# A change to a kernel

A Trainium2 kernel in raw Bass. Each change is traced through the code before it is run; then its result is given, and at the end why.

## The inputs

From the reference program:

~~~python
kernel_name = 'mk_decoder_postln_d2_seqx_r4_0848f8'
~~~

The reference program's inputs, by name, type and shape:

~~~text
x: float32 [4, 512, 256]
ctx_1024: float32 [4, 512, 256]
mask_BxSxS2_ik0: int32 [4, 512, 512]
L0_attn_W_qkv: float32 [256, 3072]
L0_attn_W_out: float32 [1024, 256]
L0_attn_b_out: float32 [256]
L0_xattn_Wq: float32 [256, 256]
L0_xattn_bq: float32 [256]
L0_xattn_Wk: float32 [256, 256]
L0_xattn_bk: float32 [256]
L0_xattn_Wv: float32 [256, 256]
L0_xattn_bv: float32 [256]
L0_xattn_rel_pos_emb: float32 [255, 16]
L0_ffn_gate_w: float32 [8, 256]
L0_ffn_w1: float32 [8, 1024, 256]
L0_ffn_w2: float32 [8, 256, 1024]
L0_ffn_w3: float32 [8, 1024, 256]
L1_attn_norm_w: float32 [4, 256]
L1_attn_W_in: float32 [4, 1024, 256]
L1_attn_conv_w: float32 [4, 512, 4]
L1_attn_conv_b: float32 [4, 512]
L1_attn_W_x: float32 [4, 96, 512]
L1_attn_W_dt: float32 [4, 512, 64]
L1_attn_b_dt: float32 [4, 512]
L1_attn_A_log: float32 [4, 512, 16]
L1_attn_D: float32 [4, 512]
L1_attn_W_out: float32 [4, 256, 512]
L1_xattn_qkv_w: float32 [768, 256]
L1_xattn_qkv_b: float32 [768]
L1_xattn_sa_out_w: float32 [256, 256]
L1_xattn_sa_out_b: float32 [256]
L1_xattn_in_proj_w: float32 [768, 256]
L1_xattn_in_proj_b: float32 [768]
L1_xattn_mha_out_w: float32 [256, 256]
L1_xattn_mha_out_b: float32 [256]
L1_xattn_lin1_w: float32 [1024, 256]
L1_xattn_lin1_b: float32 [1024]
L1_xattn_lin2_w: float32 [256, 1024]
L1_xattn_lin2_b: float32 [256]
L1_xattn_ln1_g: float32 [256]
L1_xattn_ln1_b: float32 [256]
L1_xattn_ln2_g: float32 [256]
L1_xattn_ln2_b: float32 [256]
L1_xattn_ln3_g: float32 [256]
L1_xattn_ln3_b: float32 [256]
L1_ffn_w_gate: float32 [1024, 256]
L1_ffn_w_up: float32 [1024, 256]
L1_ffn_w_down: float32 [256, 1024]
~~~

## The kernel

This version passes the check below. Parts that the changes do not touch are left out, as marked.

~~~python
import math
from contextlib import ExitStack
import concourse.bass as bass
from concourse import mybir
F32 = mybir.dt.float32
BF16 = mybir.dt.bfloat16
I32 = mybir.dt.int32
ALU = mybir.AluOpType
ACT = mybir.ActivationFunctionType
AX = mybir.AxisListType
P = 128
EXPERT = 6144
# ... lines 13 to 28 left out
class Count:
    def __init__(self, n, p, starts=None, order=None):
# ... lines 31 to 33 left out
        at, self.at = 4 * p, {}
        for r, q, g in order or [(r, q, p) for r in range(2) for q in range(2)]:
            for u in range(g, g + size[g]):
                self.at[r, q, u] = at + u - g
            at += size[g]
        assert at == 4 * n
    def one(self, b, u):
        return b * self.p + u
    def __call__(self, b, u):
        return self.one(b, u) if u < self.p else self.at[b.r, b.p, u]
# ... lines 44 to 78 left out
M_CW, M_CB, M_DTB, M_D, M_NW, M_A, M_N = 0, 16, 20, 24, 28, 30, 94
# ... lines 80 to 82 left out
def decoder(nc, d, out):
    B, S, D = d["x"].shape
    T = S // P
    KC = D // P
    NL = 4
    DI = 512
    NS = 16
    F = 1024
    FC = F // P
    NE = 8
    CI = DI // P
    with ExitStack() as ctx:
        def sb(name, shape, dt=F32):
            return ctx.enter_context(nc.sbuf_tensor(name, shape, dt))
        def sem(name):
            return ctx.enter_context(nc.semaphore(name))
        PS = ctx.enter_context(nc.psum_tensor("PS", [P, 8, 512], F32))
        ident = sb("ident", [P, P])
        ones = sb("ones", [P, P])
# ... lines 102 to 105 left out
        mcol = sb("mcol", [P, NL, M_N])
        gateW = sb("gateW", [P, KC, NE])
        wgu = sb("wgu", [P, KC, 2 * F], BF16)
        wdn = sb("wdn", [P, FC, D], BF16)
        wred = sb("wred", [P, 4])
        wmean = sb("wmean", [P, 4])
# ... lines 112 to 166 left out
        AR = sb("AR", [P, ARENA])
        class Arena:
            def __init__(self, at):
                self.at = at
            def __call__(self, shape, dt=F32):
# ... lines 172 to 176 left out
                v = AR[0:shape[0], self.at:self.at + words]
                if dt != F32:
                    v = v.bitcast(dt)
                self.at += words
                assert self.at <= ARENA, self.at
# ... lines 182 to 188 left out
        def wv(at, kc, n):
            return AR[:, at:at + kc * n].rearrange("p (c n) -> p c n", c=kc)
# ... lines 191 to 200 left out
        b_kT_at = ar.at
# ... lines 202 to 204 left out
        assert ar.at <= 33552
# ... lines 206 to 211 left out
        a_V = ar([P, T, F])
# ... lines 213 to 222 left out
        x_T = ar([P, KC, P])
# ... lines 224 to 228 left out
        mWin, mWx, mWdt, dgc = wv(0, KC, 2 * DI), wv(2048, CI, P), AR[0:64, 2560:3072], wv(3072, 16, P)
        ar = Arena(5120)
        m_xi = ar([P, CI, 515])
        m_t = ar([P, CI, 512])
# ... lines 233 to 235 left out
        mWout = ar([P, CI, D])
# ... lines 237 to 243 left out
        m_sz = [ar([P, CI, 512]) for k in range(2)]
        m_xc = ar([P, CI, 512])
        m_dl = [ar([P, CI, 512]) for k in range(2)]
        m_du = [ar([P, CI, 512]) for k in range(2)]
        assert ar.at == 34316
# ... lines 249 to 252 left out
        dgd = ar([P, CI, P])
# ... lines 254 to 257 left out
        assert ar.at <= 15884
# ... lines 259 to 268 left out
        at_probs = ar.at
# ... lines 270 to 272 left out
        at_xt = ar.at
# ... lines 274 to 279 left out
        f_h = e_pT0.rearrange("p a c n -> p (a c n)").rearrange("p (k n) -> p k n", k=4)
        ar = Arena(at_probs + 4096)
        f_hT = ar([P, 4, FC, P], BF16)
        ar = Arena(19980)
        f_q = [ar([P, T, D]) for p in range(2)]
        f_xT = [ar([P, KC, 512], BF16) for p in range(2)]
        f_sg = ar([P, 2, 512])
        c_x = lambda b: first_x[b.p] if b.r == 0 else e_R[b.p]
        ctx_b = lambda b: first_c[b.p] if b.r == 0 else s_kT[b.p].rearrange("p c n -> p (c n)").rearrange("p (t n) -> p t n", t=T)
        ld_const = sem("ld_const")
        ld_x = sem("ld_x")
        ld_msk = sem("ld_msk")
        ld_a = sem("ld_a")
        ld_b = sem("ld_b")
        ld_raw = sem("ld_raw")
        ld_ex = [sem(f"ld_ex{k}") for k in range(3)]
        ld_tok = [sem(f"ld_tok{k}") for k in range(3)]
        st_y = [sem(f"st_y{k}") for k in range(3)]
        st_x1, zeroed, scattered = sem("st_x1"), sem("zeroed"), sem("scattered")
        ld_x1, ld_cb, gathered = sem("ld_x1"), [sem(f"ld_cb{p}") for p in range(2)], [sem(f"gathered{k}") for k in range(4)]
        st_x2, ld_x2, ld_rep = sem("st_x2"), [sem(f"ld_x2{p}") for p in range(2)], sem("ld_rep")
        st_c, ld_c = sem("st_c"), [sem(f"ld_c{k}") for k in range(4)]
        ld_wdt = sem("ld_wdt")
        top_ok, rank_ps, slot_ok, lists, places = (sem("top_ok"), sem("rank_ps"), sem("slot_ok"),
                                            sem("lists"), sem("places"))
        q_rnd, wred_ok = sem("q_rnd"), sem("wred_ok")
        x_tp, x_tv, x_gu, x_si, x_hd, x_o, x_ev = (sem("x_tp"), sem("x_tv"), sem("x_gu"), sem("x_si"),
                                                   sem("x_hd"), sem("x_o"), sem("x_ev"))
        ld_e = sem("ld_e")
        ld_win = sem("ld_win")
        ld_wx = sem("ld_wx")
        ld_wo = sem("ld_wo")
# ... lines 312 to 318 stand in the diff
        dve_own_e = sem("dve_own_e")
        dve_own_x = sem("dve_own_x")
        act_own_x = sem("act_own_x")
        pj_ps, pj_ev = sem("pj_ps"), sem("pj_ev")
        tm_ps, tm_ev = sem("tm_ps"), sem("tm_ev")
        tr_ps, tr_a, tr_v = sem("tr_ps"), sem("tr_a"), sem("tr_v")
        ln_mv, ln_std, ln_out = sem("ln_mv"), sem("ln_std"), sem("ln_out")
        scores, smax, probs_ok = sem("scores"), sem("smax"), sem("probs_ok")
        pt_ps, pt_a, pt_v = sem("pt_ps"), sem("pt_a"), sem("pt_v")
        den_ok, scaled, av, o_sb = sem("den_ok"), sem("scaled"), sem("av"), sem("o_sb")
        pads, bo_ps, bo_ev = sem("pads"), sem("bo_ps"), sem("bo_ev")
        gate_ps, gate_in, gate_e = sem("gate_ps"), sem("gate_in"), sem("gate_e")
        r_init, ln0_ok = sem("r_init"), sem("ln0_ok")
        sh_ps, sh_ev = sem("sh_ps"), sem("sh_ev")
        d_ss, d_rms = sem("d_ss"), sem("d_rms")
        d_dg, d_hn, d_xc, d_sz, d_r0, d_r1, d_bc = (sem("d_dg"), sem("d_hn"), sem("d_xc"), sem("d_sz"),
                                                    sem("d_r0"), sem("d_r1"), sem("d_bc"))
        d_t, d_min, d_w, d_lb, d_lin, d_delta, d_du = (sem("d_t"), sem("d_min"), sem("d_w"), sem("d_lb"), sem("d_lin"),
                                                       sem("d_delta"), sem("d_du"))
        d_bb, d_dA, d_bx, d_scan, d_hc, d_y, d_dd, d_yz = (sem("d_bb"), sem("d_dA"), sem("d_bx"), sem("d_scan"),
                                                             sem("d_hc"), sem("d_y"), sem("d_dd"), sem("d_yz"))
        f_gu, f_sgd, f_hd = sem("f_gu"), sem("f_sgd"), sem("f_hd")
        f_ht, f_hta, f_o, f_acc = sem("f_ht"), sem("f_hta"), sem("f_o"), sem("f_acc")
        passed = sem("passed")
        f_tr, f_trv, f_xv, f_hq = sem("f_tr"), sem("f_trv"), sem("f_xv"), sem("f_hq")
        block = ctx.enter_context(nc.Block())
        ORDER = (1, 2, 3, 0)
        def head(j, q, per):
            return 2 * j + q
        def step_of(i, per):
            return (i // T, i % T) if per == 2 else (2 * (i // 8) + i % 2, i % 8 // 2)
        def part_of(pT, k, q, per):
# ... lines 351 to 357 left out
        wqkv = wv(W_QKV, KC, 3 * F)
# ... lines 359 to 362 left out
        wlin1, wlin2 = wv(W_LIN1, KC, F), wv(W_LIN2, FC, D)
# ... lines 364 to 377 left out
            def link(self, ins):
                self.mark(ins)
                self.wait()
# ... lines 381 to 383 left out
        def _(sp):
            sp.dma_start(rep, d["rep"].rearrange("(o r) n -> o r n", o=1).to_broadcast([P, 12, D])).then_inc(ld_const, 16)
            sp.dma_start(cols[:], d["cols"]).then_inc(ld_const, 16)
            sp.dma_start(mcol[:], d["mcol"].rearrange("l p n -> p l n")).then_inc(ld_const, 16)
# ... lines 388 to 400 left out
            def attention_loads(b, more):
                sp.wait_ge(av, GT.one(b, AT_B // 4))
                sp.dma_start(b_msk, d["mask"][bass.ds(b, 1)].rearrange("o (t p) n -> p (o t) n", p=P)).then_inc(ld_msk, 16)
                if more:
                    sp.wait_ge(tm_ev, TM.one(b, TM_BV))
                    sp.sem_inc(passed, 1)
# ... lines 407 to 510 left out
        def _(pool):
            pool.memset(ident[:], 0.0).then_inc(const_set, 1)
            pool.memset(sel[:], 0.0).then_inc(const_set, 1)
            pool.memset(ones[:], 1.0).then_inc(const_set, 1)
# ... lines 515 to 533 left out
            pool.memset(ln_0[:], LN64).then_inc(pads, 1)
            pool.memset(pl64[:], LN64).then_inc(pads, 1)
            pool.wait_ge(const_set, 15)
            pool.affine_select(out=from80[:], in_=from80[:], compare_op=ALU.is_ge, fill=0.0, base=-80,
                               pattern=[[0, 1]], channel_multiplier=1).then_inc(const_set, 1)
            pool.affine_select(out=from96[:], in_=from96[:], compare_op=ALU.is_ge, fill=0.0, base=-96,
                               pattern=[[0, 1]], channel_multiplier=1).then_inc(const_set, 1)
            pool.affine_select(out=ident[:], in_=ident[:], compare_op=ALU.not_equal, fill=1.0, base=0,
                               pattern=[[-1, P]], channel_multiplier=1).then_inc(const_set, 1)
            pool.affine_select(out=upper[:], in_=upper[:], compare_op=ALU.is_gt, fill=0.0, base=0,
                               pattern=[[1, P]], channel_multiplier=-1).then_inc(const_set, 1)
            for g in range(3):
                pool.wait_ge(const_set, 19 + g)
                pool.affine_select(out=sel[:], in_=sel[:], compare_op=ALU.not_equal, fill=1.0, base=-64 - 16 * g,
                                   pattern=[[-1, NS]], channel_multiplier=1).then_inc(const_set, 1)
            pool.memset(b_V, 0.0).then_inc(pads, 1)
            def scale(b, at, n, probs):
                s0 = AT(b, at)
                for i in range(n):
                    pool.wait_ge(den_ok, s0 + i + 1)
                    pool.tensor_tensor(probs[:, i % 4], probs[:, i % 4],
                                       rden[:, i % 4, :].rearrange("p (q o) -> p q o", o=1).to_broadcast([P, 2, 512]),
                                       ALU.mult).then_inc(scaled, 1)
            rows_xs = d["xs"].rearrange("o p n -> (o p) n")
            rows_ys = d["ys"].rearrange("o p n -> (o p) n")
            pool.wait_ge(zeroed, NE * CAP // 512 * 16)
            with pool.Fori(0, B) as b:
                scale(b, AT_A, 32, probs)
                scale(b, AT_B, 32, probs)
                pool.wait_ge(slot_ok, b + 1)
                pool.sem_inc(passed, 1)
                for t in range(T):
# ... lines 566 to 571 stand in the diff
                    pool.sem_inc(passed, 1)
                    pool.dma_start(tile128(d["ys"], j * 3 + k), x_y[:, k, :]).then_inc(st_y[k], 16)
            for k in range(3):
                pool.wait_ge(st_y[k], NT_MOE // 3 * 16)
            pool.wait_ge(places, 1)
            for b in range(B):
                for t in range(T):
                    for k in range(2):
# ... lines 580 to 594 stand in the diff
                    pool.tensor_tensor(m_r1, m_r0, m_h1, ALU.subtract).then_inc(d_r1, 1)
                else:
                    pool.wait_ge(d_r0, 2 * j + 2)
                    pool.tensor_tensor(m_r2, m_r1, m_h2, ALU.subtract).then_inc(d_r1, 1)
            def series(j, hf):
                pool.wait_ge(d_w, 2 * j + hf + 1)
                pool.tensor_tensor(m_u[hf], m_u[hf], m_du[j % 2][:, 2 * hf:2 * hf + 2, :], ALU.mult)
            def linear(j, hf):
                h2 = slice(2 * hf, 2 * hf + 2)
                pool.wait_ge(d_lb, 2 * j + hf + 1)
                pool.tensor_tensor(m_dl[j % 2][:, h2, :], m_dl[j % 2][:, h2, :], m_t[:, h2, :], ALU.add).then_inc(d_lin, 1)
            def delta(j, hf):
                h2 = slice(2 * hf, 2 * hf + 2)
                pool.wait_ge(d_lin, 2 * j + hf + 1)
                pool.tensor_tensor(m_dl[j % 2][:, h2, :], m_dl[j % 2][:, h2, :], m_u[hf], ALU.add).then_inc(d_delta, 1)
            def delta_x(j, hf):
                h2 = slice(2 * hf, 2 * hf + 2)
                pool.wait_ge(d_delta, 2 * j + hf + 1)
                pool.tensor_tensor(m_du[j % 2][:, h2, :], m_dl[j % 2][:, h2, :], m_xc[:, h2, :], ALU.mult).then_inc(d_du, 1)
            def start_of(i, w):
                j = i + 1
                if i >= 0 and j % B == B - 1 and j // B + 1 < NL and w in CONV_SLOT:
                    if w == CONV_SLOT[0]:
                        pool.wait_ge(sh_ps, turn(i, "cv3") + 1)
                    conv_weights(j // B + 1, CONV_SLOT.index(w))
                if i >= 0 and i % B == B - 1 and w == 18:
                    pool.wait_ge(d_y, N_STEP * i + 2)
                    direct_weights(i // B + 1)
                if w == 13:
                    split(j, 0)
                if w == 14:
                    split(j, 1)
                if w in (20, 24):
                    series(j, w // 24)
                if w in (21, 25):
                    linear(j, w // 25)
                if w in (22, 27):
                    delta(j, w // 27)
                if w in (28, 30):
                    delta_x(j, w // 2 - 14)
            def weighted(W):
                i, w = W // N_STEP, W % N_STEP
                n = w // 2
                pool.wait_ge(d_scan, W + 1)
                if w % 2 == 0:
                    pool.wait_ge(ld_c[n % 4], 16 * (4 * i + n // 4 + 1))
                if W >= 3:
# ... lines 642 to 650 stand in the diff
                for w in range(N_STEP):
                    weighted(N_STEP * i + w)
                    if i + 1 < N_ITEM:
                        start_of(i, w)
            for r in range(B // 2):
                for p in range(2):
                    scale(Two(r, p), AT_E, 16, e_probs)
        @block.scalar
        def _(act):
            act.wait_ge(ld_const, 64)
            act.activation(mcol[:, :, M_A:M_N], mcol[:, :, M_A:M_N], ACT.Exp).then_inc(act_set, 1)
            act.wait_ge(pads, 5)
            act.activation(ln_0[:], ln_0[:], ACT.Exp, scale=-1.0).then_inc(ln0_ok, 1)
            act.wait_ge(ln0_ok, 1)
            act.activation(ln_0[:], ln_0[:], ACT.Ln, bias=1.0).then_inc(ln0_ok, 1)
            act.wait_ge(ln0_ok, 2)
            act.activation(n_ln0[:], ln_0[:], ACT.Copy, scale=-(1.0 + 2.0 ** -21)).then_inc(ln0_ok, 1)
            def tr_ev(u, dst, base):
                act.wait_ge(tr_ps, TR(base, u) + 1)
                act.activation(dst, PS[:, 6, :].rearrange("p (t q) -> p t q", q=P)
                               if len(dst.shape) == 3 else PS[:, 6, :], ACT.Copy).then_inc(tr_a, 1)
            def pj(b, u, dst, func=ACT.Copy, scale=1.0, bias=0.0):
                act.wait_ge(pj_ps, PJ(b, u) + 1)
                act.activation(dst, PS[:, place(PJ, b, u, 4), :], func, bias=bias, scale=scale).then_inc(pj_ev, 1)
            def ln(b, i):
                act.wait_ge(ln_mv, LN(b, i) + 1)
                act.activation(std[:], mv[:, :, 1], ACT.Sqrt, bias=epsc[:, 0:1]).then_inc(ln_std, 1)
            def attend(b, at, n, src, per, probs, pT):
                s0, g0 = AT(b, at), GT(b, at // 4)
                def exps(i):
                    s = s0 + i
                    act.wait_ge(smax, s + 1)
# ... lines 683 to 691 left out
                def copy(k):
# ... lines 693 to 695 left out
                    act.activation(part_of(pT, k, 1, per), PS[:, 5, :].rearrange("p (c q) -> p c q", q=P), ACT.Copy).then_inc(pt_a, 1)
                for i in range(n + LAG):
                    if at == AT_B and i % 2 == 0:
# ... lines 699 to 701 left out
                    if i < n:
                        exps(i)
                    if i >= LAG and at != AT_B:
                        copy(i - LAG)
            def project(b, prior=None):
                for u, dst in ((TR_X, XT), (TR_C, CT)):
                    tr_ev(u, dst[:, 0, :], b)
                    act.activation(dst[:, 1, :], PS[:, 7, :], ACT.Copy).then_inc(tr_v, 1)
                for c in range(8):
                    if c == 2 and prior is not None:
                        gate_exp(prior)
                    pj(b, PJ_A + 2 * c, a_qT[:, c, :], scale=0.125)
                    pj(b, PJ_A + 2 * c + 1, a_kT[:, c, :])
            def gate_exp(b):
                act.wait_ge(gate_in, b + 1)
                act.activation(g_t[4][:], g_t[2][:], ACT.Exp)
                act.activation(g_t[5][:], g_t[3][:], ACT.Exp).then_inc(gate_e, 1)
            def attention(b):
                attend(b, AT_A, 32, lambda i, q: PS[:, 2 * (i % 2) + q, :], 2, probs, pT)
                for c in range(4):
                    pj(b, PJ_BK + c, b_kT[:, c, :], ACT.Identity, bias=cols[:, C_BK + c:C_BK + c + 1])
                ln(b, 0)
                tr_ev(TR_LNA, XT[:, 0, :], b)
                for c in range(4):
                    pj(b, PJ_BQ + c, b_qT[:, c, :], ACT.Identity, 0.25, cols[:, C_BQ + c:C_BQ + c + 1])
                attend(b, AT_B, 32, lambda i, q: b_S[:, i % 2, q, :], 4, probs, pT)
                ln(b, 1)
                tr_ev(TR_LNB, XT[:, 0, :], b)
            project(0)
            with act.Fori(0, B - 1) as b:
                attention(b)
# ... lines 733 to 747 stand in the diff
                    act.sem_inc(passed, 1)
                    act.wait_ge(x_hd, j * 2)
                    act.activation(x_sg[:, hf], PS[:, 2 * hf, :].rearrange("p (c q) -> p c q", q=P), ACT.Silu).then_inc(x_si, 1)
                if not last:
                    token_T(j + 1)
            with act.Fori(0, NT_MOE - 1) as j:
                expert(j, False)
            expert(NT_MOE - 1, True)
            own = Own(act, act_own_x, 0, 0)
            of = {}
            def norm_sum(j):
                b = j % B
                if j < B:
                    act.wait_ge(ln_out, LN(b, 2) * T + T)
                else:
                    act.wait_ge(sh_ev, turn(j - 3, "o3") + 1)
                if j > 0:
                    act.wait_ge(sh_ps, turn(j - 3, "t1") + 1)
                for t in range(T):
                    ins = act.activation(m_hn[:, t, :], R_all[:, b, t, :], ACT.Square, accum_out=ss[:, t:t + 1])
                own.link(ins)
                act.activation(rms[:], ss[:], ACT.Sqrt, bias=epsc[:, 0:1], scale=1.0 / D).then_inc(d_ss, 1)
                act.preload_act_table_set("natural_log_exp_and_others")
            def norm(j):
                b = j % B
                act.wait_ge(d_rms, j + 1)
                for t in range(T):
                    act.activation(m_hn[:, t, :], R_all[:, b, t, :], ACT.Copy, scale=rms[:, t:t + 1]).then_inc(d_hn, 1)
            def taken(i, name):
                act.wait_ge(sh_ps, turn(i, name) + 1)
                return PS[:, 7, :]
            def xi_out(i, c):
                src = taken(i, f"xi{c}")
                act.activation(m_xi[:, c, 3:515], src, ACT.Copy).then_inc(sh_ev, 1)
            def opening(i, w):
# ... lines 783 to 787 left out
                if w in (27, 28):
                    c = w - 27
                    src = taken(i, f"t{c}")
                    at = M_NW + c
                    act.activation(m_hT[:, c, :], src, ACT.Copy, scale=mcol[:, j // B, at:at + 1]).then_inc(sh_ev, 1)
# ... lines 793 to 796 left out
            def start_of(i, w):
# ... lines 798 to 801 left out
                if w in (2, 4, 6, 8):
                    c = w // 2 - 1
                    src = taken(i, f"cv{c}")
                    act.activation(m_xc[:, c, :], src, ACT.Identity, bias=mcol[:, l, M_CB + c:M_CB + c + 1]).then_inc(sh_ev, 1)
                if w == 13:
# ... lines 807 to 809 left out
                    act.activation(m_r0, src, ACT.Copy)
                    act.activation(m_h1, src, ACT.Copy, scale=from80[:, 0:1]).then_inc(d_r0, 1)
                    act.wait_ge(d_r0, 2 * j + 1)
                    act.sem_inc(sh_ev, 1)
                if w == 14:
                    act.wait_ge(d_r1, 2 * j + 1)
                    act.activation(m_h2, m_r1, ACT.Copy, scale=from96[:, 0:1]).then_inc(d_r0, 1)
                if w == 15 and j > 0:
                    act.wait_ge(d_delta, 2 * j)
                if 15 <= w < 19:
                    c = w - 15
                    src = taken(i, f"dt{c}")
                    bias = mcol[:, l, M_DTB + c:M_DTB + c + 1]
                    act.activation(m_t[:, c, :], src, ACT.Abs, bias=bias)
                    act.activation(m_dl[j % 2][:, c, :], src, ACT.Relu, bias=bias).then_inc(sh_ev, 1)
                if w == 15:
                    act.wait_ge(d_r1, 2 * j + 2)
                    act.activation(m_bc[j % 2], m_r2, ACT.Copy).then_inc(d_bc, 1)
# ... lines 828 to 844 left out
                        act.wait_ge(d_min, 2 * j + hf + 1)
                        of[j, hf, 1] = own.mark(act.activation(u2, ts2, ACT.Square, scale=1.0 / math.sqrt(3.0), bias=sq_b[:, 0:1]))
                if w - 1 in Z_SLOT:
                    c = Z_SLOT.index(w - 1)
                    src = taken(i, f"z{c}")
                    act.activation(m_sz[j % 2][:, c, :], src, ACT.Copy).then_inc(sh_ev, 1)
            def silus(i):
                if i + 1 < N_ITEM:
                    act.wait_ge(sh_ev, turn(i, "cv3") + 1)
                    act.activation(m_xc, m_xc, ACT.Silu).then_inc(d_xc, 1)
                if i >= 0:
                    act.wait_ge(sh_ev, turn(i - 1, "z3") + 1)
                    act.activation(m_sz[i % 2], m_sz[i % 2], ACT.Silu).then_inc(d_sz, 1)
                act.preload_act_table_set("natural_log_exp_and_others")
            def decay(W):
                i, w = W // N_STEP, W % N_STEP
                n, hf = w // 2, w % 2
                if w < 2:
                    act.wait_ge(d_delta, 2 * i + hf + 1)
                if W >= 4:
                    act.wait_ge(d_scan, W - 3)
                for c in range(2):
                    cc = 2 * hf + c
                    at = M_A + cc * NS + n
                    ins = act.activation(m_dA[:, W % 4, c, 1:512], m_dl[i % 2][:, cc, 1:512], ACT.Exp,
                                         scale=mcol[:, i // B, at:at + 1])
                ins.then_inc(d_dA, 1)
            act.preload_act_table_set("natural_log_exp_and_others")
            ln(0, 2)
            for w in range(11, N_STEP):
                opening(-2, w)
            for w in range(N_STEP):
# ... lines 877 to 888 stand in the diff
                decay(W)
            for i in range(N_ITEM):
                for w in range(N_STEP):
                    W = N_STEP * i + w
                    if i + 1 < N_ITEM:
                        start_of(i, w)
                    if W + 3 < N_STEP * N_ITEM:
                        decay(W + 3)
                    if w == 8:
                        silus(i)
                    if i + 2 < N_ITEM:
                        opening(i, w)
            def ln_e(b, i):
                act.wait_ge(ln_mv, LN(b, i) + 1)
                act.activation(std_e[b.p][:], mv_e[b.p][:, :, 1], ACT.Sqrt, bias=epsc[:, 0:1]).then_inc(ln_std, 1)
            def hidden(pair, k):
                b, t = pair[k // T], k % T
                for i in range(2):
                    n = (b.r * 8 + k) * 2 + i
                    act.wait_ge(f_gu, n + 1)
                    if n >= 2:
                        act.wait_ge(f_hd, n - 1)
                    act.activation(f_sg[:, i, :], PS[:, 2 * i, :], ACT.Silu, scale=fq[b.p][:, t, 2:3]).then_inc(f_sgd, 1)
            def moved_h(pair, k):
                n = pair[0].r * 8 + k
                act.wait_ge(f_ht, n + 1)
                if n >= 4:
                    act.wait_ge(f_o, n - 3)
                for g in range(2):
                    ins = act.activation(f_hT[:, n % 4, 4 * g:4 * g + 4, :],
                                         PS[:, 4 + g, :].rearrange("p (c q) -> p c q", q=P), ACT.Copy)
                ins.then_inc(f_hta, 1)
# ... lines 921 to 974 left out
        def _(pe):
            pe.wait_ge(const_set, 22)
            pe.wait_ge(dve_set, 1)
            def tr(b, u, src, c0=0, ln=None):
# ... lines 979 to 981 left out
                for t in range(T):
                    if ln is not None:
                        pe.wait_ge(ln_out, LN(b, ln) * T + t + 1)
                    for c in range(KC):
                        ins = pe.transpose(PS[:, 6 + c, t * P:(t + 1) * P], src[:, t, (c0 + c) * P:(c0 + c + 1) * P], ident[:])
# ... lines 987 to 1001 left out
            def attend(b, at, n, qT, kT, V, per, ot, masked, probs, pT, between=None):
                s0, g0, o0 = AT(b, at), GT(b, at // 4), OT(b, ot)
# ... lines 1004 to 1019 left out
                def moved_on(i):
                    k = i - LAG
                    if 0 <= k < n:
# ... lines 1023 to 1026 left out
                        for q in range(2):
                            for c in range(4):
                                ins = pe.transpose(PS[:, 4 + q, c * P:(c + 1) * P],
                                                   probs[:, k % 4, q, c * P:(c + 1) * P], ident[:])
# ... lines 1031 to 1063 left out
            def rank(b):
                pe.wait_ge(top_ok, b + 1)
                pe.matmul(PS[:, 5, 0:T * NE], upper[:], g_t[6][:].rearrange("p t e -> p (t e)"), start=True, stop=True)
                pe.matmul(PS[:, 5, T * NE:2 * T * NE], ones[:], g_t[6][:].rearrange("p t e -> p (t e)"),
                          start=True, stop=True).then_inc(rank_ps, 1)
            def project(b, prior=None):
# ... lines 1070 to 1082 left out
                for t in range(T):
                    for j in range(2):
                        tm(b, TM_AV + 2 * t + j, XT, t, wqkv, n0=2 * F + j * 512, n=512)
            def attention(b):
# ... lines 1087 to 1089 left out
                def keys():
                    for c in range(4):
                        pj(b, PJ_BK + c, wbk, CT, c)
                attend(b, AT_A, 32, a_qT, a_kT, a_V, 2, OT_A, False, probs, pT, keys)
                for t in range(T):
                    tm(b, TM_AO + t, a_oT, t, waout, kc=FC)
                for t in range(T):
                    tm(b, TM_BV + t, CT, t, wbv)
                tr(b, TR_LNA, X, ln=0)
                pe.wait_ge(tr_a, TR.one(b, TR_LNB))
                pe.wait_ge(tr_v, TR.one(b, TR_LNB))
                for c in range(4):
                    pj(b, PJ_BQ + c, wbq, XT, c)
                pe.wait_ge(pj_ev, PJ.one(b, PJ_EK))
                pe.wait_ge(tm_ev, TM.one(b, TM_EV))
                attend(b, AT_B, 32, b_qT, b_kT, b_V, 4, OT_B, True, probs, pT)
                for t in range(T):
                    for m in range(4):
                        ins = pe.transpose(PS[:, t, m * P:(m + 1) * P], b_oT[:, m, t * P:(t + 1) * P], ident[:])
                    ins.then_inc(bo_ps, 1)
                tr(b, TR_LNB, X, ln=1)
                pe.wait_ge(tr_a, TR.one(b, TR_CB))
                pe.wait_ge(tr_v, TR.one(b, TR_CB))
                for t in range(T):
                    for k in range(KC):
                        ins = pe.matmul(PS[:, 4, t * NE:(t + 1) * NE], XT[:, k, t * P:(t + 1) * P], gateW[:, k, :],
                                        start=k == 0, stop=k == KC - 1)
                ins.then_inc(gate_ps, 1)
            project(0)
            with pe.Fori(0, B - 1) as b:
                attention(b)
                project(b + 1, b)
            attention(B - 1)
            rank(B - 1)
            pe.wait_ge(wred_ok, 1)
            pe.matmul(PS[:, 0, 0:3], ones[:], wred[:, 0:3], start=True, stop=True).then_inc(wmean_ps, 1)
            def token_T(j, jj, k):
                pe.wait_ge(ld_tok[k], jj * 16 + 16)
                for c in range(KC):
# ... lines 1129 to 1135 stand in the diff
                pe.sem_inc(passed, 1)
                pe.wait_ge(x_tv, j + 1)
                for hf in range(2):
                    for f in range(4):
                        for w, bank in ((xw1[k], 2 * hf), (xw3[k], 2 * hf + 1)):
                            for kc in range(KC):
                                f0 = (4 * hf + f) * P
                                ins = pe.matmul(PS[:, bank, f * P:(f + 1) * P], w[:, kc, f0:f0 + P], x_T[:, kc, :],
                                                start=kc == 0, stop=kc == KC - 1)
                    ins.then_inc(x_gu, 1)
                if not last:
                    token_T(j + 1, jj + (k + 1) // 3, (k + 1) % 3)
                pe.wait_ge(x_ev, j)
                pe.sem_inc(passed, 1)
                for f in range(FC):
                    if f % 4 == 0:
                        pe.wait_ge(x_hd, j * 2 + (f // 4 + 1))
                    ins = pe.matmul(PS[:, 5 + k, 0:D], x_h[:, f, :], xw2[k][:, f, :], start=f == 0, stop=f == FC - 1)
                ins.then_inc(x_o, 1)
            with pe.Fori(0, NT_MOE // 3 - 1) as j:
                for k in range(3):
                    expert(j, k, False)
            for k in range(3):
                expert(NT_MOE // 3 - 1, k, k == 2)
            pe.wait_ge(x_ev, NT_MOE)
            def free(i, name):
                if turn(i, name):
                    pe.wait_ge(sh_ev, turn(i, name))
                return PS[:, 7, :]
            def project_in(c, bank):
                for k in range(KC):
                    ins = pe.matmul(bank, mWin[:, k, c * P:(c + 1) * P], m_hT[:, k, :], start=k == 0, stop=k == KC - 1)
                return ins
            def opening(i, w):
                j = i + 2
                if w in (26, 27):
                    bank = free(i, f"t{w - 26}")
                    for t in range(T):
                        if w == 26:
                            pe.wait_ge(d_hn, j * T + t + 1)
                        ins = pe.transpose(bank[:, t * P:(t + 1) * P], m_hn[:, t, (w - 26) * P:(w - 25) * P], ident[:])
# ... lines 1177 to 1181 left out
            def start_of(i, w):
                j = i + 1
                l = j // B
                if w < 8:
                    c, half = w // 2, w % 2
                    bank = PS[:, 7, :]
                    if half == 0:
                        bank = free(i, f"cv{c}")
                        pe.wait_ge(d_dg, l * CI + c + 1)
                    for k in (2 * half, 2 * half + 1):
                        ins = pe.matmul(bank, dgc[:, 4 * c + k, :], m_xi[:, c, k:k + 512], start=k == 0, stop=k == 3)
                    if half:
                        ins.then_inc(sh_ps, 1)
                if w in (11, 12):
# ... lines 1196 to 1200 left out
                    for c in (2 * w - 22, 2 * w - 21):
                        ins = pe.matmul(bank, mWx[:, c, :], m_xc[:, c, :], start=c == 0, stop=c == CI - 1)
# ... lines 1203 to 1209 left out
                if w in Z_SLOT:
                    c = Z_SLOT.index(w)
                    bank = free(i, f"z{c}")
                    project_in(CI + c, bank).then_inc(sh_ps, 1)
            def end_of(i, w):
                if w in O_SLOT:
# ... lines 1216 to 1220 left out
                    for c in range(CI):
                        ins = pe.matmul(bank[:, 0:D], m_sz[(i - 1) % 2][:, c, t * P:(t + 1) * P], mWout[:, c, :],
                                        start=c == 0, stop=c == CI - 1)
# ... lines 1224 to 1232 left out
            def direct(i, hf):
                pe.wait_ge(d_dd, i // B + 1)
                if i:
                    pe.wait_ge(d_yz, 4 * i - 2 + 2 * hf)
                for c in (2 * hf, 2 * hf + 1):
                    pe.matmul(PS[:, c, :], dgd[:, c, :], m_xc[:, c, :], start=True, stop=False)
            def add_up(W):
# ... lines 1240 to 1242 left out
                for c in range(2):
                    ins = pe.matmul(PS[:, 2 * hf + c, :], ident[:], m_HC[:, W % 3, c, :], start=False, stop=n == NS - 1)
# ... lines 1245 to 1274 left out
            def quantised(pair, p):
                b = pair[p]
                pe.wait_ge(f_tr, b.b + 1)
                for c in range(KC):
                    for t in range(T):
                        ins = pe.transpose(PS[:, 6 + c, t * P:(t + 1) * P], f_q[b.p][:, t, c * P:(c + 1) * P], ident[:])
                ins.then_inc(f_trv, 1)
            def gate_up(pair, k):
# ... lines 1283 to 1285 left out
                for i in range(2):
# ... lines 1287 to 1289 left out
                    for g in range(2):
                        for kc in range(KC):
                            ins = pe.matmul(PS[:, 2 * i + g, :], f_xT[b.p][:, kc, t * P:(t + 1) * P],
                                            wgu[:, kc, g * F + i * 512:g * F + (i + 1) * 512],
                                            start=kc == 0, stop=kc == KC - 1)
                    ins.then_inc(f_gu, 1)
            def down(pair, k):
                n = pair[0].r * 8 + k
                pe.wait_ge(f_hq, n + 1)
                for c in range(FC):
                    ins = pe.transpose(PS[:, 4 + c // 4, (c % 4) * P:(c % 4 + 1) * P],
                                       f_h[:, n % 4, c * P:(c + 1) * P], ident[:])
# ... lines 1302 to 1330 left out
            for r in range(B // 2):
# ... lines 1332 to 1336 left out
                for b in pair:
                    tr(b, TR_LND, e_X[b.p], ln=3)
# ... lines 1339 to 1346 left out
                for b in pair:
                    tr(b, TR_E1, e_R[b.p], ln=4)
# ... lines 1349 to 1359 left out
                for b in pair:
                    tr(b, TR_E2, e_R[b.p], ln=5)
# ... lines 1362 to 1378 left out
        def _(v):
            v.wait_ge(ld_const, 64)
            v.wait_ge(act_set, 1)
            v.tensor_scalar(mcol[:, :, M_A:M_N], mcol[:, :, M_A:M_N], -1.0, None, ALU.mult).then_inc(r_init, 1)
# ... lines 1383 to 1388 left out
            v.sem_inc(dve_set, 1)
            v.wait_ge(dve_set, 1)
            v.wait_ge(const_set, 22)
            def settle():
                v.sem_inc(passed, 1)
# ... lines 1394 to 1401 left out
            def ln(b, i, own, buf, g=None, beta=None):
                for t in range(T):
                    ins = v.bn_stats(bst[:, t, :], buf[:, t, :])
                own.link(ins)
                settle()
                for t in range(T):
                    ins = v.bn_aggr(mv[:, t, :], bst[:, t, :])
                ins.then_inc(ln_mv, 1)
                v.wait_ge(ln_std, LN(b, i) + 1)
                own.link(v.reciprocal(rstd[:], std[:]))
                if g is None:
                    for t in range(T):
                        v.tensor_scalar(buf[:, t, :], buf[:, t, :], mv[:, t, 0:1], rstd[:, t:t + 1],
                                        ALU.subtract, ALU.mult).then_inc(ln_out, 1)
                else:
                    for t in range(T):
                        ins = v.scalar_tensor_tensor(out=buf[:, t, :], in0=buf[:, t, :], scalar=mv[:, t, 0:1],
                                                     in1=rep[:, g, :], op0=ALU.subtract, op1=ALU.mult)
                    own.link(ins)
                    for t in range(T):
                        v.scalar_tensor_tensor(out=buf[:, t, :], in0=buf[:, t, :], scalar=rstd[:, t:t + 1],
                                               in1=rep[:, beta, :], op0=ALU.mult, op1=ALU.add).then_inc(ln_out, 1)
                v.wait_ge(ln_out, LN(b, i) * T + T)
            def attend(b, at, n, own, per, ot, zero_key, out_T, masked, pT):
                s0, g0 = AT(b, at), GT(b, at // 4)
# ... lines 1427 to 1484 left out
            def attention(b):
# ... lines 1486 to 1488 left out
                v.sem_inc(passed, 1)
                v.wait_ge(scattered, b * 2 * T * 16)
                v.sem_inc(passed, 1)
# ... lines 1492 to 1496 left out
                ln(b, 0, own, X)
# ... lines 1498 to 1512 left out
                ln(b, 1, own, X)
# ... lines 1514 to 1579 left out
                                     l_thr[:].rearrange("p (o k) -> p o k", o=1).to_broadcast([P, NE, 16]), ALU.is_gt))
            own.link(v.tensor_reduce(l_n[:], l_cmp[:], AX.X, ALU.add))
            own.link(v.tensor_copy(l_inc[:, 0:1], l_n[:, 0:1]))
            for e in range(1, NE - 1):
                own.link(v.tensor_tensor(l_inc[:, e:e + 1], l_inc[:, e - 1:e], l_n[:, e:e + 1], ALU.add))
            def over_tiles(a):
                return a[:, 0:NE - 1].rearrange("p (o e) -> p o e", o=1).to_broadcast([P, NT_MOE, NE - 1])
            jb = l_j[:].rearrange("p (j o) -> p j o", o=1).to_broadcast([P, NT_MOE, NE - 1])
            own.link(v.tensor_tensor(l_hit[:], jb, over_tiles(l_inc), ALU.is_ge))
            own.link(v.tensor_reduce(l_e[:], l_hit[:], AX.X, ALU.add))
            own.link(v.tensor_tensor(l_hit[:], l_hit[:], over_tiles(l_n), ALU.mult))
            own.link(v.tensor_reduce(l_r[:], l_hit[:], AX.X, ALU.add))
            own.link(v.tensor_tensor(l_r[:], l_j[:], l_r[:], ALU.subtract))
            own.link(v.scalar_tensor_tensor(out=l_r[:], in0=l_e[:], scalar=CAP // P, in1=l_r[:], op0=ALU.mult, op1=ALU.add))
            own.link(v.tensor_scalar(l_r[:], l_r[:], NE * CAP // P - 1.0, None, ALU.min))
            own.link(v.tensor_copy(e_list[:], l_e[:]))
            v.tensor_copy(r_list[:], l_r[:]).then_inc(lists, 1)
            def per_pair(a):
                return a.rearrange("p (o e) -> p o e", o=1).to_broadcast([P, B * 2 * T, NE - 1])
            pairs = s_all[:].rearrange("p b n -> p (b n)")
            own.link(v.tensor_scalar(l_gap[:], l_n[:, 0:NE - 1], float(P), -float(CAP), ALU.mult, ALU.add))
            own.link(v.tensor_tensor(s_hit[:], pairs.rearrange("p (n o) -> p n o", o=1).to_broadcast([P, B * 2 * T, NE - 1]),
                                     per_pair(r_base[:, 1:NE]), ALU.is_ge))
            own.link(v.tensor_tensor(s_hit[:], s_hit[:], per_pair(l_gap[:]), ALU.mult))
            own.link(v.tensor_reduce(s_off[:], s_hit[:], AX.X, ALU.add))
            own.link(v.tensor_tensor(s_off[:], s_off[:], pairs, ALU.add))
            v.tensor_copy(g_idx[:].rearrange("p b n -> p (b n)"), s_off[:]).then_inc(places, 1)
            parts = [(w_raw[:, 0:4096].rearrange("p (c n) -> p c n", c=KC)[:, :, 0:F], KC),
                     (w_raw[:, 0:4096].rearrange("p (c n) -> p c n", c=KC)[:, :, F:2 * F], KC),
                     (w_raw[:, 4096:6144].rearrange("p (c n) -> p c n", c=FC), FC)]
            v.wait_ge(ld_raw, 32)
            for i, (raw, _) in enumerate(parts):
                ins = v.tensor_reduce(wred[:, i:i + 1], raw, AX.XY, ALU.add, apply_absolute_value=True)
# ... lines 1613 to 1618 stand in the diff
                    ins = v.tensor_scalar(raw[:, c, :], raw[:, c, :], wscale[:, i:i + 1], ROUND, ALU.mult, ALU.add)
            own.link(ins)
            v.tensor_scalar(w_raw, w_raw, ROUND - 1.0, ROUND + 1.0, ALU.max, ALU.min).then_inc(q_rnd, 1)
            own.close()
            def expert(jj, k):
                j = jj * 3 + k
                for hf in range(2):
                    v.wait_ge(x_si, j * 2 + (hf + 1))
                    v.sem_inc(passed, 1)
                    v.tensor_tensor(x_h[:, 4 * hf:4 * hf + 4, :], PS[:, 2 * hf + 1, :].rearrange("p (c q) -> p c q", q=P),
                                    x_sg[:, hf], ALU.mult).then_inc(x_hd, 1)
                v.wait_ge(x_o, j + 1)
                v.sem_inc(passed, 1)
                v.wait_ge(st_y[k], jj * 16)
                v.tensor_copy(x_y[:, k, :], PS[:, 5 + k, 0:D]).then_inc(x_ev, 1)
            with v.Fori(0, NT_MOE // 3) as j:
                for k in range(3):
                    expert(j, k)
            v.wait_ge(dve_set, 2)
            v.wait_ge(st_x1, B * 16)
            v.wait_ge(scattered, B * 2 * T * 16)
            own = Own(v, dve_own_x, 0, 0)
            def inverse(j):
                v.wait_ge(d_ss, j + 1)
                v.reciprocal(rms[:], rms[:]).then_inc(d_rms, 1)
            v.memset(m_xi[:, :, 0:3], 0.0)
            for b in range(B):
                v.wait_ge(ld_x1, B * 16)
                v.wait_ge(gathered[b], 2 * T * 16)
                for k in range(2):
                    for t in range(T):
                        ins = v.scalar_tensor_tensor(out=R_all[:, b, t, :], in0=c_b[b][:, 1 + k, t, :],
# ... lines 1651 to 1654 left out
                ln(b, 2, own, R_all[:, b])
# ... lines 1656 to 1743 left out
            def quantised(b):
# ... lines 1745 to 1748 left out
                v.tensor_scalar(f[:, :, 2], f[:, :, 0], wmean[:, 0:1], None, ALU.mult)
                v.tensor_scalar(f[:, :, 3], f[:, :, 0], wmean[:, 1:2], None, ALU.mult)
# ... lines 1751 to 1758 left out
            def hidden(pair, k):
# ... lines 1760 to 1772 left out
                v.tensor_scalar(f[:, t, 6:7], f[:, t, 4:5], wmean[:, 2:3], None, ALU.mult)
# ... lines 1774 to 1874 left out
def kernel(**a):
# ... lines 1876 to 1897 left out
    M = "L1_attn_"
    def mvec(v, k):
        return v.reshape(4, -1, 128, k).transpose(0, 2, 1, 3).reshape(4, 128, -1)
    mcol = np.concatenate([mvec(g[M + "conv_w"], 4), mvec(g[M + "conv_b"], 1), mvec(g[M + "b_dt"], 1),
                           mvec(g[M + "D"], 1), mvec(g[M + "norm_w"], 1), mvec(g[M + "A_log"], 16)], 2)
    wx = t(M + "W_x")
    arrays = {
        "x": g["x"], "ctx": g["ctx_1024"], "mask": g["mask_BxSxS2_ik0"],
        "rep": rep, "cols": cols, "mcol": mcol,
# ... lines 1907 to 1929 left out
~~~

## The check

Each version is built for the chip and then run in the instruction-level simulator with its race detector on. The run must end, and the outputs must be finite and agree with the reference within bounds. A version can fail by a data race, a semaphore race, a deadlock, NaN or inf, wrong values, a read of memory that it has not written, or a refusal by the build. The simulator fills memory that was never written with NaN and refuses most reads of bytes that still belong to an earlier tile.

## Change 1, to the kernel above

~~~diff
--- before.py
+++ after.py
@@ -312,7 +312,7 @@
         const_set = sem("const_set")
         act_set = sem("act_set")
         dve_set = sem("dve_set")
-        wmean_ps = sem("wmean_ps")
+        wmean_ps, wmean_ok = sem("wmean_ps"), sem("wmean_ok")
         st_out = [sem(f"st_out{p}") for p in range(2)]
         dve_own = sem("dve_own")
         dve_own_m = sem("dve_own_m")
@@ -566,6 +566,18 @@
                     for k in range(2):
                         pool.indirect_dma_start(rows_xs, bass.IndirectOffsetOnAxis(slots[:, k * T + t:k * T + t + 1], 0),
                                                 X[:, t, :], None).then_inc(scattered, 16)
+            def conv_weights(l, c):
+                for k in range(4):
+                    at = M_CW + 4 * c + k
+                    ins = pool.tensor_scalar(dgc[:, 4 * c + k, :], ident[:], mcol[:, l, at:at + 1], None, ALU.mult)
+                ins.then_inc(d_dg, 1)
+            def direct_weights(l):
+                for c in range(CI):
+                    ins = pool.tensor_scalar(dgd[:, c, :], ident[:], mcol[:, l, M_D + c:M_D + c + 1], None, ALU.mult)
+                ins.then_inc(d_dd, 1)
+            for c in range(CI):
+                conv_weights(0, c)
+            direct_weights(0)
             with pool.Fori(0, NT_MOE // 3) as j:
                 for k in range(3):
                     pool.wait_ge(x_ev, j * 3 + (k + 1))
@@ -580,15 +592,6 @@
                         pool.indirect_dma_start(c_b[b][:, 1 + k, t, :], None, rows_ys,
                                                 bass.IndirectOffsetOnAxis(g_idx[:, b, k * T + t:k * T + t + 1], 0)
                                                 ).then_inc(gathered[b], 16)
-            def conv_weights(l, c):
-                for k in range(4):
-                    at = M_CW + 4 * c + k
-                    ins = pool.tensor_scalar(dgc[:, 4 * c + k, :], ident[:], mcol[:, l, at:at + 1], None, ALU.mult)
-                ins.then_inc(d_dg, 1)
-            def direct_weights(l):
-                for c in range(CI):
-                    ins = pool.tensor_scalar(dgd[:, c, :], ident[:], mcol[:, l, M_D + c:M_D + c + 1], None, ALU.mult)
-                ins.then_inc(d_dd, 1)
             def split(j, k):
                 if k == 0:
                     pool.wait_ge(d_r0, 2 * j + 1)
@@ -642,9 +645,6 @@
                     pool.wait_ge(d_y, W - 2)
                 pool.tensor_tensor(m_HC[:, W % 3], m_H[:, W % 3, :].rearrange("p (c s) -> p c s", c=2),
                                    m_cb[:, n % 4:n % 4 + 1, :].to_broadcast([P, 2, 512]), ALU.mult).then_inc(d_hc, 1)
-            for c in range(CI):
-                conv_weights(0, c)
-            direct_weights(0)
             for w in range(N_STEP):
                 start_of(-1, w)
             for i in range(N_ITEM):
@@ -733,15 +733,15 @@
                 project(b + 1, b)
             attention(B - 1)
             gate_exp(B - 1)
+            def token_T(j):
+                act.wait_ge(x_tp, j + 1)
+                act.activation(x_T, PS[:, 4, 0:KC * P].rearrange("p (c q) -> p c q", q=P), ACT.Copy).then_inc(x_tv, 1)
+            token_T(0)
             act.wait_ge(q_rnd, 1)
             for c in range(KC):
                 act.activation(wgu[:, c, :], w_raw[:, 2 * F * c:2 * F * (c + 1)], ACT.Identity, bias=nround[:, 0:1])
             act.activation(wdn[:], w_raw[:, 4096:6144].rearrange("p (c n) -> p c n", c=FC), ACT.Identity,
                            bias=nround[:, 0:1]).then_inc(dve_set, 1)
-            def token_T(j):
-                act.wait_ge(x_tp, j + 1)
-                act.activation(x_T, PS[:, 4, 0:KC * P].rearrange("p (c q) -> p c q", q=P), ACT.Copy).then_inc(x_tv, 1)
-            token_T(0)
             def expert(j, last):
                 for hf in range(2):
                     act.wait_ge(x_gu, j * 2 + (hf + 1))
@@ -877,12 +877,10 @@
                 start_of(-1, w)
                 if w == 2:
                     ln(1, 2)
-                if w == 6:
-                    ln(2, 2)
-                if w == 7:
-                    ln(3, 2)
                 if w == 8:
                     silus(-1)
+                if w in (9, 10):
+                    ln(w - 7, 2)
                 opening(-1, w)
             act.preload_act_table_set("natural_log_exp_and_others")
             for W in range(3):
@@ -1129,7 +1127,7 @@
                     ins = pe.transpose(PS[:, 4, c * P:(c + 1) * P], x_tok[:, k, c * P:(c + 1) * P], ident[:])
                 ins.then_inc(x_tp, 1)
             token_T(0, 0, 0)
-            pe.wait_ge(dve_set, 2)
+            pe.wait_ge(wmean_ok, 1)
             def expert(jj, k, last):
                 j = jj * 3 + k
                 pe.wait_ge(ld_ex[k], jj * 16 + 16)
@@ -1613,6 +1611,7 @@
             ins.then_inc(wred_ok, 1)
             v.wait_ge(wmean_ps, 1)
             own.link(v.tensor_scalar(wmean[:, 0:3], PS[:, 0, 0:3], 1.0 / (F * D), 1e-5, ALU.mult, ALU.max))
+            v.sem_inc(wmean_ok, 1)
             own.link(v.reciprocal(wscale[:, 0:3], wmean[:, 0:3]))
             for i, (raw, kc) in enumerate(parts):
                 for c in range(kc):
~~~

### Trace

1. Hunks in order.
 - Semaphores: `wmean_ok` is added beside `wmean_ps`.
 - Pool: `conv_weights`, `direct_weights` and the calls for layer 0 move ahead of the expert loop. They write `dgc` (AR words 3072 to 5120) and `dgd`, read `ident` and `mcol`, and increment `d_dg` four times and `d_dd` once.
 - Pool: the old definitions and the old calls after `gathered` go.
 - Act: `token_T(0)` moves ahead of the `q_rnd` wait and the `wgu`/`wdn` writes. It reads PSUM bank 4 and writes `x_T`.
 - Act: `ln(2, 2)` and `ln(3, 2)` move from w = 6, 7 to w = 9, 10, after `silus(-1)`.
 - PE: `pe.wait_ge(dve_set, 2)` becomes `pe.wait_ge(wmean_ok, 1)`.
 - DVE: `v.sem_inc(wmean_ok, 1)` follows the linked write of `wmean`.

2. What did PE's old wait protect? `dve_set` reaches 2 when Act finishes `wdn`, which follows DVE's `q_rnd`. PE's next work after `token_T(0,0,0)` is the expert matmuls into banks 0 to 3. DVE reads `PS[:, 0, 0:3]` for `wmean`, so bank 0 must be free first. `own.link` does `self.mark(ins)` and `self.wait()`, so DVE passes it only after the read completes; the sem_inc comes after. The new wait therefore covers the bank 0 read.

3. Do other consumers need the old wait? `wgu` and `wdn` are read by PE in `gate_up` and `down`, much later. PE's path there goes through `pe.wait_ge(x_ev, NT_MOE)`. DVE's experts wait on `x_si`, which Act issues after the `wdn` activation, and Act is one in-order queue; DVE also retains `v.wait_ge(dve_set, 2)` after the loop, before the work that later PE steps consume. The order survives.

4. Does `token_T(0)` on Act deadlock or collide? PE's first `token_T` needs `ld_tok[0]` and then increments `x_tp`; it precedes PE's new wait. Act waits for `x_tp >= 1`, copies bank 4 and increments `x_tv`. No dependence on `q_rnd` returns to PE through this exchange. Does the early `x_T` write overlap something live, since `x_T` is an arena tile? Its old readers are attention-phase accesses, and the raw weights `w_raw` may lie in the arena too. At its old place, the write came after `q_rnd`, that is, after DVE's quantisation.

5. Placement of `x_T`: the lines that place `w_raw` and the start of the arena of `x_T` are left out. `x_tok`, `xw1`, and `w_raw` must coexist with the token load, since `ld_tok` and `ld_ex` have no printed tie to `q_rnd`. The overlap of `x_T` with `w_raw` cannot be settled from the print. Attention reads of the region by PE are before `x_tp` in PE order, and `rank` is preceded by Act's and DVE's final work on that region.

6. Pool's early writes: `dgc` is `wv(3072, 16, P)`, words 3072 to 5120 of `AR`. Which tiles own these words in the MoE phase? `wqkv = wv(W_QKV, KC, 3 * F)` takes 2 × 3072 = 6144 words in the attention phase, at an offset left out. The expert buffers `xw1`, `xw2`, `xw3` and `x_tok` have left-out placements. In the old code the writes came after `places` and all `st_y` waits, thus after every expert had finished.

7. What precedes the writes now? Pool has waited `slot_ok` for the last batch, whose producer is DVE after the gate matmul. That follows every PE projection of all batches: `project(B-1)` precedes `attention(B-1)`, whose gate matmul feeds the slots. So attention weights at low `AR` addresses are dead by then. The scatter reads `X`, which is not `dgc`.

8. Are `ident` and `mcol` ready? Pool wrote `ident` itself and waited on `const_set` partially: the loop `pool.wait_ge(const_set, 19 + g)` reaches 21, which includes the four selects. For `mcol`, the columns M_CW and M_D come from `ld_const`; Pool has no printed wait on it, but `slot_ok` descends from DVE, which began with `v.wait_ge(ld_const, 64)`. The columns altered by Act and DVE are M_A onward, disjoint.

9. Are `dgc` and `dgd` safe through the expert loop? `dgd` sits in an arena past the `assert ar.at == 34316`, and the lines that give its exact start are left out. The mamba loads of `mWin` and others use neighbours at 0 to 3072; their waits are left out. The shift of `dgd` against expert weights is likewise unprinted.

10. Layer norm moves: `ln(b, i)` on Act waits `ln_mv` and writes `std`. DVE runs `ln(b, 2, own, R_all[:, b])` in order b = 0 to 3 and waits `ln_std`. Act now passes `silus(-1)` at w = 8 before `ln(2,2)`. `silus(-1)` waits `sh_ev` at `cv3`, whose Act increment occurs in `start_of(-1, 8)`, fed by PE from `d_dg` and `m_xi`.

11. Does that chain need DVE past `ln(2,2)`? `m_xi` is filled on Act by `xi_out` from `m_hT`, from `m_hn`, which needs `norm(0)`: `d_rms` from DVE's `inverse(0)`. Item 0 relies on `ln(0, 2)`, and opening(-2) must receive `inverse(0)` from DVE; where it sits among the `ln` calls is in lines 1651 to 1656. `ln(1,2)` at w = 2 already followed those openings. Item 1's `norm_sum` in `opening(-1, w)` waits only for `LN(1, 2)`, and item 2 comes in a later opening. Act's steps w = 3 to 8 use PE work and Pool's `d_dg`, now earlier. No cycle appears, unless a DVE step for w in 9 or 10 precedes its `ln`; the previous order had DVE's normalisations ahead.

12. Weighing: semaphore and PSUM exchanges close. The riskiest access is the early `dgc`/`dgd` write over arena words; `slot_ok` closes its attention readers, while the expert-buffer placement is unprinted. Should that overlap exist, a data race would be the failure. The forecast is a pass.

Verdict before the run: it passes the check (chance of passing: 66 in 100).

### Result

The version passed the check. It also gave the right result on a Trainium2 chip.

## Why change 1 passed

A near version failed with a data race:

~~~text
PsumBankConflict: PSUM bank conflict (core 0): PE WRITE(PS) and the earlier DVE READ(PS) both use PSUM bank 4, partitions 0-31, and nothing orders them: the earlier instruction is DVE instruction #1990 and engine PE is only synchronized with DVE instructions through #1989.
Prior Instruction I-21167 : DVE TensorScalarPtr wait:S[wmean_ps]>=1 out=[dt.float32@wmean_set:[[4, 128], [1, 3]]] in=[dt.float32@PS_set+2304:[[4096, 128], [1, 3]], 0.000003814697265625, 0.00001] op0=AluOpType.mult reverse0=False op1=AluOpType.max reverse1=False apply_transpose=False is_tensor_scalar_addr=False is_scalar_tensor_tensor=False is_tensor_tensor_scan=False negate_second_output=False  update:S[dve_own_m]++1
[cut]
~~~

From that version to this one:

~~~diff
--- before.py
+++ after.py
@@ -313,5 +313,5 @@
         act_set = sem("act_set")
         dve_set = sem("dve_set")
-        wmean_ps = sem("wmean_ps")
+        wmean_ps, wmean_ok = sem("wmean_ps"), sem("wmean_ok")
         st_out = [sem(f"st_out{p}") for p in range(2)]
         dve_own = sem("dve_own")
@@ -1121,5 +1121,5 @@
             rank(B - 1)
             pe.wait_ge(wred_ok, 1)
-            pe.matmul(PS[:, 4, KC * P:KC * P + 3], ones[:], wred[:, 0:3], start=True, stop=True).then_inc(wmean_ps, 1)
+            pe.matmul(PS[:, 0, 0:3], ones[:], wred[:, 0:3], start=True, stop=True).then_inc(wmean_ps, 1)
             def token_T(j, jj, k):
                 pe.wait_ge(ld_tok[k], jj * 16 + 16)
@@ -1128,4 +1128,5 @@
                 ins.then_inc(x_tp, 1)
             token_T(0, 0, 0)
+            pe.wait_ge(wmean_ok, 1)
             def expert(jj, k, last):
                 j = jj * 3 + k
@@ -1610,5 +1611,6 @@
             ins.then_inc(wred_ok, 1)
             v.wait_ge(wmean_ps, 1)
-            own.link(v.tensor_scalar(wmean[:, 0:3], PS[:, 4, KC * P:KC * P + 3], 1.0 / (F * D), 1e-5, ALU.mult, ALU.max))
+            own.link(v.tensor_scalar(wmean[:, 0:3], PS[:, 0, 0:3], 1.0 / (F * D), 1e-5, ALU.mult, ALU.max))
+            v.sem_inc(wmean_ok, 1)
             own.link(v.reciprocal(wscale[:, 0:3], wmean[:, 0:3]))
             for i, (raw, kc) in enumerate(parts):
~~~

The easiest break is the PSUM bank that holds the mean. PE writes `PS[:, 0, 0:3]`, and DVE reads it in the `wmean` tensor_scalar. PE's next printed writes go to bank 4 in `token_T(0, 0, 0)`, then to bank 0 in the first expert (`2 * hf` with hf = 0). With `pe.wait_ge(dve_set, 2)` gone, `pe.wait_ge(wmean_ok, 1)` keeps the second apart. `own.link` marks the read and waits for it, so `v.sem_inc(wmean_ok, 1)` follows its completion.

The near version had the mean at `PS[:, 4, KC * P:KC * P + 3]` and no `wmean_ok`. The message's offset 2304 is 4 × 512 + 256, so bank 4. PE wrote bank 4 while synchronized with DVE only through #1989, one short of the reading #1990. That write is likely the first `token_T` transpose, which waits only for `ld_tok`.

Two differences cure it: bank 0 takes the mean away from the transposes, and the wait guards bank 0. The rule is in the message, and the Trainium skill's PSUM page agrees: two engines on one bank and quadrant collide even at different columns. Leaving out only the wait is not run.

The trace in hindsight. The forecast was right. Step 2 decided it: bank 0 is read by DVE, and `own.link` before the sem_inc orders PE behind that read. Step 12 ranked the early `dgc`/`dgd` writes as riskiest; the near version broke at a PSUM bank instead, a place the trace had closed for this version.

One word of step 11 is false: item 1's `norm_sum` does not wait only for LN(1, 2), since for j > 0 it also has `act.wait_ge(sh_ps, turn(j - 3, "t1") + 1)`. The slip is harmless, because Act has already passed that count in `opening(-2, 28)`. Steps 5, 6 and 9 rested on left-out arena placements, step 7 on the left-out producer of `slot_ok`, and step 11 on left-out DVE lines. The pass settles these doubts for the simulator: no race over `x_T`, `dgc` or `dgd`, and no cycle from moving `ln(2, 2)` and `ln(3, 2)`. The chip run gave the right result as well.

To carry over. When a broad wait is narrowed so that an engine can start earlier, list every PSUM bank that engine writes before and after the new wait, and check each against the other engine's still-pending read by bank and quadrant, not by column.
